# A change to a kernel

A Trainium2 kernel in raw Bass. Each change is traced through the code before it is run; then its result is given, and at the end why.

## The inputs

From the reference program:

~~~python
kernel_name = 'mk_prb_d1_jaxref_r4_495c89'
~~~

The reference program's inputs, by name, type and shape:

~~~text
L0_attn_x: float32 [4, 1024, 512]
L0_attn_log_decay: float32 [16]
L0_attn_Wq: float32 [512, 512]
L0_attn_Wk: float32 [512, 512]
L0_attn_Wv: float32 [512, 512]
L0_attn_Wo: float32 [512, 512]
L0_attn_Wg1: float32 [512, 32]
L0_attn_Wg2: float32 [32, 512]
L0_attn_norm_w: float32 [512]
L0_ffn_Wg: float32 [512, 8]
L0_ffn_w1: float32 [8, 512, 2048]
L0_ffn_w2: float32 [8, 2048, 512]
~~~

## The kernel

This version passes the check below. Parts that the changes do not touch are left out, as marked.

~~~python
from contextlib import ExitStack
import concourse.bass as bass
import numpy as np
from concourse import mybir
F32 = mybir.dt.float32
F32R = mybir.dt.float32r
BF16 = mybir.dt.bfloat16
I32 = mybir.dt.int32
U32 = mybir.dt.uint32
ALU = mybir.AluOpType
ACT = mybir.ActivationFunctionType
AX = mybir.AxisListType
P = 128
BATCH, SEQ, D = 4, 1024, 512
# ... lines 15 to 17 left out
DT = D // P
HEADS, HD = 16, 32
HPG = P // HD
GROUPS = HEADS // HPG
TPG = 4
GT = TPG * P
SUPERS = TILES // TPG
ATTN_UNITS = SUPERS * GROUPS
WSET = ("q", "k", "v", "o")
EPS = 1e-5
EXPERTS, TOP, FF = 8, 2, 2048
CAP = -(-5 * TOKENS * TOP // (4 * EXPERTS))
SLOT_TILES = CAP // P
FT = FF // P
FPC = 4
FCHUNKS = FT // FPC
QUADS = P // 32
BLOCKS = [4, 1, 1, 4]
LAST = len(BLOCKS) - 1
SPARES = LAST - 1
MAIN = (BLOCKS[0] + BLOCKS[LAST]) * P
FIRST = [sum(BLOCKS[:j]) for j in range(len(BLOCKS))]
COLUMN = [0, MAIN // P, MAIN // P + 1, BLOCKS[0]]
BY_ACT = [(n + 1) // 2 for n in BLOCKS]
BY_DVE = [n // 2 for n in BLOCKS]
REC = 2 + EXPERTS
PAD_ROWS = max(BLOCKS) * P
# ... lines 45 to 48 left out
def build(nc, x, log_decay, wq, wk, wv, wo, wg1, wg2, norm_w, w_route, w1, w2, out):
    assert sum(BLOCKS) * P == CAP and CAP % P == 0 and set(BLOCKS[1:LAST]) == {1}
    xn_dram = nc.dram_tensor("xn_rows", (TOKENS, D), F32, kind="Internal").ap()
# ... lines 52 to 57 left out
    main_cols, spare_cols = slice(0, MAIN // P), slice(MAIN // P, SLOT_TILES)
    with ExitStack() as ctx:
# ... lines 60 to 65 left out
        xg = sb("gathered", [P, 2, D])
        slot_rec = sb("slot_rec", [P, SLOT_TILES, REC])
        gather_base = sb("gather_base", [P, SLOT_TILES])
        first_row = sb("first_row", [P, BLOCKS[0]], I32)
# ... lines 70 to 73 left out
        slot_gate = sb("slot_gate", [P, SLOT_TILES])
# ... lines 75 to 78 left out
        for n in "vqk":
            w_hi[n], w_lo[n] = (asb(f"w{n}_{part}", [P, DT, D], F32R) for part in ("hi", "lo"))
# ... lines 81 to 83 left out
        GATE_HI, GATE_LO = slice(0, HD), slice(HD, 2 * HD)
        LOG_HI, LOG_LO = slice(2 * HD, 2 * HD + EXPERTS), slice(2 * HD + EXPERTS, 2 * (HD + EXPERTS))
        LOG_BOTH = slice(LOG_HI.start, LOG_LO.stop)
        logitsT = asb("logitsT", [LOG_BOTH.stop, GT])
        g2_parts = asb("wg2_parts", [P, D], F32R)
# ... lines 89 to 97 left out
        before = asb("before", [P, P], BF16)
# ... lines 99 to 112 left out
        v = asb("v", [P, TPG, D])
        update = asb("update", [P, TPG, P])
# ... lines 115 to 138 left out
        x_res = asb("x_res", [P, TPG, D])
        y_attn = asb("y_attn", [P, 2, D])
        w_hi["o"], w_lo["o"] = (asb(f"wo_{part}", [P, DT, D], F32R) for part in ("hi", "lo"))
        loading = ExitStack()
        attn_raw = sb("attn_raw", [P, UNITS, D], F32, loading)
# ... lines 144 to 146 left out
        xn = asb("xn", [P, TPG, D])
        x_in = asb("x_in", [P, TPG, D])
        small_raw = asb("small_raw", [P, DT, HD + EXPERTS])
        g2_raw = asb("wg2_raw", [P, D])
        g2_hi = asb("wg2_hi", [P, D], F32R)
# ... lines 152 to 160 left out
        def ffn_chunk(c):
            for name, parts in (("w1_hi", w1_hi), ("w1_lo", w1_lo), ("w2_hi", w2_hi), ("w2_lo", w2_lo)):
                parts[c] = esb(f"{name}{c}", [P, FPC, D], F32R)
        ffn_chunk(0)
        xT_hi, xT_lo = [], []
        for j, n in enumerate(BLOCKS):
# ... lines 167 to 170 left out
        h_hi = [esb(f"h_hi{i}", [P, max(BLOCKS) * P], F32R) for i in range(2)]
        h_lo = [esb(f"h_lo{i}", [P, max(BLOCKS) * P], F32R) for i in range(2)]
        raw = esb("raw_weights", [P, UNITS, D])
        y = esb("y", [P, max(BLOCKS), D])
        x_blocks = esb("x_blocks", [P, D])
        experts_only.close()
        banks = [ctx.enter_context(nc.psum_tensor(f"bank{i}", [P, D], F32)) for i in range(8)]
        proj, sc, o_bank, t_bank = banks[0:2], banks[2:6], banks[6], banks[7]
        y_bank, xt_bank, h_bank = [banks[0], banks[1], banks[6], banks[7]], banks[2:4], banks[4:6]
# ... lines 180 to 182 left out
        LOGITS, COUNTS = slice(0, TPG * 2 * EXPERTS), slice(TPG * 2 * EXPERTS, (3 * TPG + 1) * EXPERTS)
        names = """decays_loaded decay_cols_made small_loaded norm_col_halved consts_made tables_made tables_masked decay_made carry_zero diff_ready
# ... lines 185 to 195 left out
            ffn_hi ffn_lo y_done y_by_act y_by_dve""".split()
        names += [f"{n}{j}" for j in range(1, LAST) for n in ("spare_h_done", "spare_h_ready", "spare_turned",
                  "spare_hi_made", "spare_lo_made", "spare_y_done", "spare_y_by_act")]
        S = {n: sem(n) for n in names}
# ... lines 200 to 205 left out
        first_gathered = [sem(f"first_gathered{i}") for i in range(BLOCKS[0])]
        x_gathered = [sem(f"x_gathered{i}") for i in range(2)]
        y_added = [sem(f"y_added{i}") for i in range(max(BLOCKS))]
# ... lines 209 to 216 left out
        def expert_blocks(eng, e, main, spare, skipped, used=None):
# ... lines 218 to 225 left out
            main(LAST)
        def turns(j, follows):
            if j == 0:
                tiles = [(i, nj) for nj in range(1, LAST + 1) for i in range(BLOCKS[nj])]
                return dict(zip(range(5, FT, 2), tiles))
            if j == LAST and follows:
                return dict(zip(range(6, FT, 3), [(i, 0) for i in range(BLOCKS[0])]))
            return {}
        def main_added(counts, e, j):
            return (counts[0] + counts[LAST]) * e + (counts[0] if j else 0)
        HELD = 4
        def held(e, j, f):
            return e == EXPERTS - 1 and j == LAST and f >= FT - HELD
# ... lines 239 to 244 left out
        def evicted(e, j):
            done = [("y_by_act", main_added(BY_ACT, e, j)), ("y_by_dve", main_added(BY_DVE, e, j))]
            return done + [(f"spare_y_by_act{k}", e + (0 < k < j)) for k in range(1, LAST)]
        def split_units(j, f, follows):
            if j == 0 and f < 8:
                return [(0, 8 + 3 * f + i) for i in range(3)]
            if j == LAST and follows and 5 <= f < 13:
# ... lines 252 to 257 left out
        def unit_source(e, u):
            c, i = u // 8, u % 8
            if i < FPC:
                return w1[e].rearrange("(q t d) f -> t q d f", q=QUADS, t=DT)[i, :, :, c * D:(c + 1) * D]
# ... lines 262 to 272 left out
        def gate_bank(u):
            return proj[0] if u < ATTN_UNITS - 1 else proj[1]
# ... lines 275 to 287 left out
        def _(sp):
# ... lines 289 to 330 left out
            for u in range(ATTN_UNITS):
# ... lines 332 to 337 left out
                if u == ATTN_UNITS - GROUPS:
# ... lines 339 to 380 left out
            for i, s in enumerate(y_added):
                sp.wait_ge(s, 16 * EXPERTS * sum(n > i for n in BLOCKS))
        @block.gpsimd
        def _(pool):
# ... lines 385 to 422 left out
            def decayed_k(u):
# ... lines 424 to 427 left out
                g_.tensor_tensor(by_chunk(kdT[:, :])[:, 0:n, :], by_chunk(kT[:, :])[:, 0:n, :],
                                 k_decay[:, u % GROUPS, :].unsqueeze(1).to_broadcast([P, n, P]), ALU.mult).then_inc(S["kdT_ready"], 1)
            def decayed_q(u):
# ... lines 431 to 433 left out
                g_.tensor_tensor(by_chunk(qdT[:, :]), by_chunk(qT[:, :]), decay_cols(q_decay[:, u % GROUPS, :]),
                                 ALU.mult).then_inc(S["qd_ready"], 1)
# ... lines 436 to 444 left out
            for j, n in enumerate(BLOCKS):
                const(g_.iota(slot_rec[:, COLUMN[j]:COLUMN[j] + n, 0:1].rearrange("p j o -> p (j o)"),
# ... lines 447 to 450 left out
            for i in range(SPARES):
                rows = slice(MAIN + i * P, MAIN + (i + 1) * P)
                parts.append((COLUMN[1 + i] * REC, by_expert[:, rows, :].rearrange("e p r -> p e r")))
# ... lines 454 to 458 left out
            pool.dma_start(out[TOKENS:TOKENS + PAD_ROWS, :].rearrange("(i p) d -> p i d", p=P),
                           y_attn[:, 0:1, :].to_broadcast([P, PAD_ROWS // P, D])).then_inc(S["pads_init"], 16)
# ... lines 461 to 471 left out
            def first_gathers():
# ... lines 473 to 475 left out
                for i in range(BLOCKS[0]):
# ... lines 477 to 479 left out
            norm_scale(2)
            norm_scale(3)
            for u in range(ATTN_UNITS):
                g, i = u // GROUPS, u % GROUPS
                if i == 0:
                    pool.wait_ge(S["scored"], u + 1)
                    for t, r in ROUTES[:2]:
                        route(g, t, r)
                if u < ATTN_UNITS - 1:
                    decayed_k(u + 1)
                if i < 2:
                    for t, r in ROUTES[2 + 3 * i:5 + 3 * i]:
                        route(g, t, r)
                if u > 0:
                    head_scales(u - 1)
                if u < ATTN_UNITS - 1:
                    decayed_q(u + 1)
                if i == 1 and 0 < g < SUPERS - 1:
                    norm_scale(2 * (g + 1) + 1)
                if i == GROUPS - 1 and g < SUPERS - 1:
                    if g < SUPERS - 2:
                        norm_scale(2 * (g + 2))
                if u == ATTN_UNITS - 3:
                    first_gathers()
            def gather(e, j, only=None):
                for i in range(BLOCKS[j]) if only is None else only:
                    nth, col = FIRST[j] + i, COLUMN[j] + i
                    if e > 0 or nth >= BLOCKS[0] + 2:
                        wait(pool, ("x_turned", SLOT_TILES * e + nth - 1))
                    for q in range(QUADS):
                        pool.indirect_dma_start(xg[:, nth % 2, q * P:(q + 1) * P], None, xn_pieces,
                                                bass.IndirectOffsetOnAxis(ap=gather_row[:, col, q:q + 1], axis=0),
                                                bounds_check=QUADS * TOKENS - 1, oob_is_err=False).then_inc(x_gathered[nth % 2], 16)
            def scatter(e, j):
                for i in range(BLOCKS[j]):
                    if 0 < j < LAST:
                        pool.wait_ge(S[f"spare_y_by_act{j}"], e + 1)
                    else:
                        written = main_added(BY_DVE if i % 2 else BY_ACT, e, j) + i // 2 + 1
                        wait(pool, ("y_by_dve" if i % 2 else "y_by_act", written))
                    col = COLUMN[j] + i
                    pool.indirect_dma_start(out[:, :], bass.IndirectOffsetOnAxis(ap=add_row[:, col:col + 1], axis=0),
                                            y[:, i, :], None, compute_op=ALU.add).then_inc(y_added[i], 16)
            def confirm(e, j):
                for i in range(BLOCKS[j]):
                    uses = [sum(n > i for n in BLOCKS[:k]) for k in (j + 1, len(BLOCKS))]
                    wait(pool, (y_added[i], 16 * uses[1] * e + 16 * uses[0]))
                pool.sem_inc(S["adds_over"], 1)
            head_scales(ATTN_UNITS - 1)
            for s in y_stored:
                pool.wait_ge(s, 16 * TILES // 2)
            pool.wait_ge(S["pads_init"], 16)
            pool.wait_ge(S["gather_rows_ready"], 1)
            for e in range(EXPERTS):
                for j in range(1, LAST + 1):
                    gather(e, j)
                pool.wait_ge(S["add_rows_ready"], e + 1)
                for j in range(LAST):
                    scatter(e, j)
                    if j < LAST - 1:
                        confirm(e, j)
                if e < EXPERTS - 1:
                    pool.wait_ge(S["gather_rows_ready"], e + 2)
                    gather(e + 1, 0, (0, 1))
                confirm(e, LAST - 1)
                if e < EXPERTS - 1:
                    gather(e + 1, 0, (2, 3))
                scatter(e, LAST)
                if e < EXPERTS - 1:
                    confirm(e, LAST)
        @block.scalar
        def _(act):
            a = nc.scalar
            act.wait_ge(S["decay_cols_made"], HPG)
            act.wait_ge(S["consts_made"], 2)
            for i in range(GROUPS):
                a.activation(k_decay[:, i, :], cols_left[:, :], ACT.Exp, scale=ld_col[:, i:i + 1])
                a.activation(q_decay[:, i, :], cols_past[:, :], ACT.Exp, scale=ld_col[:, i:i + 1])
            a.activation(chunk_decay[:, :], ld_col[:, :], ACT.Exp, scale=float(P)).then_inc(S["decay_made"], 1)
            def decay_tables(heads):
                act.wait_ge(S["diff_ready"], 1)
                for h in heads:
                    a.activation(intra_decay[:, h, :], diff[:, :], ACT.Exp, scale=ld_row[:, h:h + 1]).then_inc(S["tables_made"], 1)
# ... lines 563 to 568 left out
            def weights_high(n, ts=range(DT)):
                if n == "o":
                    act.wait_ge(S["norm_col_halved"], 1)
                for t in ts:
                    u = WSET.index(n) * DT + t
                    act.wait_ge(attn_raw_loaded[u % UNITS], 16 * (u // UNITS + 1))
                    scale = norm_col[:, t:t + 1] if n == "o" else 1.0
                    a.activation(w_hi[n][:, t, :], attn_raw[:, u % UNITS, :], ACT.Copy, scale=scale).then_inc(S["attn_w_hi"], 1)
# ... lines 577 to 584 left out
            def silu_v(t):
                act.wait_ge(S["v_projected"], t + 1)
                a.activation(v[:, t % TPG, :], v_bank(t)[:, :], ACT.Silu).then_inc(S["v_ready"], 1)
            def copy_logits(g):
                act.wait_ge(S["small_projected"], g + 1)
                a.copy(logitsT[LOG_BOTH, :], small_bank(g)[LOG_BOTH, :]).then_inc(S["logits_copied"], 1)
            def gate_high(g):
                act.wait_ge(S["small_projected"], g + 1)
                a.copy(g1T_parts[0:HD, :], small_bank(g)[0:HD, :])
                a.copy(g1T_parts[HD:2 * HD, :], small_bank(g)[0:HD, :]).then_inc(S["g1_hi_made"], 1)
            def split_high(e, u):
                act.wait_ge(raw_loaded[u % UNITS], 16 * (FPC * e + u // UNITS + 1))
                if e == 0 and u == 0:
                    act.wait_ge(S["v_projected"], TILES)
                if e == 0 and u == FPC:
                    act.wait_ge(S["q_projected"], ATTN_UNITS)
                if e == 0 and u == UNITS:
                    act.wait_ge(S["y_ready"], TILES)
                    for s in y_stored:
                        act.wait_ge(s, 16 * TILES // 2)
                a.copy(unit_parts(u)[0], raw[:, u % UNITS, :]).then_inc(S["ffn_hi"], 1)
            def oT_high(u):
                act.wait_ge(S["normed_ready"], u + 1)
                act.wait_ge(S["attn_w_lo"], WEIGHT_UNITS)
                wait(act, ("out_projected", TPG * (u // GROUPS)))
                a.copy(oT_hi[:, u % GROUPS, :], normed[:, :]).then_inc(S["oT_hi_made"], 1)
            def square(u):
                act.wait_ge(S["gated_turned"], u + 1)
                a.activation(squares_of(u), turned_of(u), ACT.Square).then_inc(S["squared"], 1)
            weights_high("q", (0, 1))
            xnT_high(0)
            weights_high("q", (2,))
            xnT_high(1)
            weights_high("q", (3,))
            for t in range(2, TPG):
                xnT_high(t)
            weights_high("k")
            act.wait_ge(S["small_loaded"], 16 * 7)
            a.copy(small_parts[:, :, GATE_HI], small_raw[:, :, 0:HD]).then_inc(S["small_hi"], 1)
            a.copy(small_parts[:, :, LOG_HI], small_raw[:, :, HD:]).then_inc(S["small_hi"], 1)
            decay_tables(range(HPG, 2 * HPG))
            weights_high("v")
            a.copy(g2_hi[:, :], g2_raw[:, :]).then_inc(S["small_hi"], 1)
            copy_logits(0)
            gate_high(0)
            decay_tables(range(2 * HPG, HEADS))
            silu_q(0)
            silu_k(0)
            for t in range(TPG - 1):
                silu_v(t)
            weights_high("o")
            silu_v(TPG - 1)
            def first_high(i):
                act.wait_ge(S["x_turned"], i + 1)
                a.copy(xT_hi[0][:, :, i * P:(i + 1) * P],
                       first_bank[i][:, :].rearrange("p (t c) -> p t c", t=DT)).then_inc(S["xT_hi_made"], 1)
            def turned_high(m, j, i):
                act.wait_ge(S["x_turned"], m + 1)
                a.copy(token_cols(xT_hi[j], i), by_k_tile(x_blocks)).then_inc(S["xT_hi_made"], 1)
            def copy_kd(u):
                act.wait_ge(S["kd_turned"], u + 1)
                n = carried_chunks(u)
                a.copy(kd[:, 0:n, :], by_chunk(t_bank[:, :])[:, 0:n, :]).then_inc(S["kd_ready"], 1)
            copy_kd(0)
            for u in range(ATTN_UNITS):
                g, i = u // GROUPS, u % GROUPS
                act.wait_ge(S["gate_projected"], u + 1)
                wait(act, ("gated_ready", u))
                a.activation(tanh_g[:, :], gate_bank(u)[:, :], ACT.Tanh, scale=0.5).then_inc(S["tanh_ready"], 1)
                if u > 0:
                    square(u - 1)
                if u < ATTN_UNITS - 1:
                    silu_k(u + 1)
                    silu_q(u + 1)
                if i == 2 and g < SUPERS - 1:
                    for j in range(TPG):
                        xnT_high(TPG * (g + 1) + j)
                if i == GROUPS - 1 and g < SUPERS - 1:
                    copy_logits(g + 1)
                if u < ATTN_UNITS - 1:
                    copy_kd(u + 1)
                if 1 < u < ATTN_UNITS - 1:
                    oT_high(u - 2)
                if u == ATTN_UNITS - 2:
                    for n in range(FPC, UNITS):
                        split_high(0, n)
                if i == GROUPS - 1 and g < SUPERS - 1:
                    gate_high(g + 1)
                    for j in range(TPG):
                        silu_v(TPG * (g + 1) + j)
                if u == ATTN_UNITS - GROUPS:
                    for n in range(FPC):
                        split_high(0, n)
            for i in range(3):
                first_high(i)
            oT_high(ATTN_UNITS - 3)
            square(ATTN_UNITS - 1)
            oT_high(ATTN_UNITS - 2)
            first_high(3)
            oT_high(ATTN_UNITS - 1)
            def expert(e, follows):
                def rows_out(j):
                    for i in range(0, BLOCKS[j], 2):
                        col = COLUMN[j] + i
                        done = (f"spare_y_done{j}", e + 1) if 0 < j < LAST else ("y_done", main_added(BLOCKS, e, j) + i + 1)
                        act.wait_ge(S["add_rows_ready"], e + 1)
                        wait(act, done, ("adds_over", len(BLOCKS) * e + j))
                        a.activation(y[:, i, :], y_bank[i][:, :], ACT.Copy, scale=slot_gate[:, col:col + 1]
                                     ).then_inc(S[f"spare_y_by_act{j}" if 0 < j < LAST else "y_by_act"], 1)
                def main(j):
                    n, turn = BLOCKS[j], turns(j, follows)
                    for f in range(FT):
                        act.wait_ge(S["h_done"], main_count(e, j) + f + 1)
                        a.activation(h_parts(e, j, f)[0][:, 0:n * P], h_bank[f % 2][:, 0:n * P], ACT.Relu).then_inc(S["h_hi_ready"], 1)
                        if f in turn:
                            i, nj = turn[f]
                            turned_high(SLOT_TILES * e + SLOT_TILES * (nj == 0) + FIRST[nj] + i, nj, i)
                        for de, u in split_units(j, f, follows):
                            split_high(e + de, u)
                        if j == 0 and f == 9:
                            act.wait_ge(S["rec_loaded"], 32 * (e + 1))
                            wait(act, ("add_rows_ready", e))
                            a.activation(slot_exp[:, :, :], slot_rec[:, :, 1:], ACT.Exp).then_inc(S["exp_ready"], 1)
                    rows_out(j)
                def spare(j):
                    for c in range(FCHUNKS + 1):
                        if c < FCHUNKS:
                            act.wait_ge(S[f"spare_h_done{j}"], FCHUNKS * e + c + 1)
                            a.activation(xg[:, c % 2, :], h_bank[c % 2][:, :], ACT.Relu).then_inc(S[f"spare_h_ready{j}"], 1)
                        if c > 0:
                            wait(act, (f"spare_turned{j}", FCHUNKS * e + c))
                            a.copy(h_hi[(c - 1) % 2][:, :], xt_bank[(c - 1) % 2][:, :]).then_inc(S[f"spare_hi_made{j}"], 1)
                    rows_out(j)
                expert_blocks(act, e, main, spare, (("spare_h_ready", FCHUNKS), ("spare_hi_made", FCHUNKS), ("spare_y_by_act", 1)))
            for e in range(EXPERTS):
                expert(e, e < EXPERTS - 1)
        @block.vector
        def _(dve):
            v_ = nc.vector
            steps = [0]
            def step(instruction):
                steps[0] += 1
                instruction.then_inc(S["dve_step"], 1)
                dve.wait_ge(S["dve_step"], steps[0])
            def norm_pair(pair):
                j = pair % 2 * 2
                for i in (j, j + 1):
                    dve.wait_ge(x_in_loaded[i], 16 * (pair // 2 + 1))
# ... lines 733 to 737 left out
            def normalise(t):
# ... lines 739 to 741 left out
                v_.tensor_scalar(xn[:, j, :], x_in[:, j, :], moments[:, j, 0:1], rstd[:, j:j + 1],
                                 ALU.subtract, ALU.mult).then_inc(S["xn_ready"], 1)
            def xnT_low(t):
                j = t % TPG
                cols = slice(j * P, (j + 1) * P)
                dve.wait_ge(S["xnT_hi_made"], t + 1)
                v_.tensor_tensor(xnT_lo[:, :, cols], turned_xn(t), xnT_hi[:, :, cols].bitcast(F32), ALU.subtract).then_inc(S["xnT_lo_made"], 1)
            def weights_low(n, ts=range(DT)):
                for t in ts:
                    u = WSET.index(n) * DT + t
                    dve.wait_ge(S["attn_w_hi"], u + 1)
                    hi = w_hi[n][:, t, :].bitcast(F32)
                    if n == "o":
                        ins = v_.scalar_tensor_tensor(w_lo[n][:, t, :], attn_raw[:, u % UNITS, :], norm_col[:, t:t + 1], hi,
                                                      ALU.mult, ALU.subtract)
                    else:
                        ins = v_.tensor_tensor(w_lo[n][:, t, :], attn_raw[:, u % UNITS, :], hi, ALU.subtract)
                    ins.then_inc(S["attn_w_lo"], 1)
# ... lines 760 to 764 left out
            def mask(u, rs):
                dve.wait_ge(S["scored"], u + 1)
                dve.wait_ge(S["tables_masked"], min(u + 1, 2))
                for r in rs:
                    v_.tensor_tensor(by_chunk(scores[:, r, :]), by_chunk(sc[r][:, :]),
                                     decay_cols(intra_decay[:, u % GROUPS * HPG + r, :]), ALU.mult).then_inc(S["masked"], 1)
            def mean_square(u):
                dve.wait_ge(S["squared"], u + 1)
                step(v_.tensor_reduce(sum_sq[:, :], squares_of(u).rearrange("p (b e) -> p b e", e=HD), AX.X, ALU.add))
                v_.tensor_scalar(mean_sq[:, u % 2, :], sum_sq[:, :], 1.0 / (4 * HD), EPS, ALU.mult, ALU.add).then_inc(S["mean_sq_ready"], 1)
# ... lines 775 to 798 left out
            def read_counts(g):
                dve.wait_ge(S["counted"], g + 1)
                dve.wait_ge(S["carry_zero"], 1)
                counts = o_bank[:, COUNTS].rearrange("p (t e) -> p t e", e=EXPERTS)
                step(v_.tensor_tensor(place_of[:, :, :], counts[:, 0:TPG, :],
                                      taken[:, :].unsqueeze(1).to_broadcast([P, TPG, EXPERTS]), ALU.add))
                v_.tensor_tensor(taken[:, :], counts[:, TPG, :], taken[:, :], ALU.add).then_inc(S["counts_read"], 1)
            def give_slots(g):
                step(v_.tensor_tensor(place_sel[:, :, :, :], chosen[:, :, :, :],
                                      place_of[:, :, :].unsqueeze(2).to_broadcast([P, TPG, TOP, EXPERTS]), ALU.mult))
                step(v_.tensor_reduce(place[:, :, :], place_sel[:, :, :, :], AX.X, ALU.add))
                v_.tensor_scalar(over[:, :, :], place[:, :, :], float(CAP), float(DROPPED), ALU.is_ge, ALU.mult)
                step(v_.scalar_tensor_tensor(slot_f[:, :, :], chosen_no[:, :, :], float(CAP), place[:, :, :], ALU.mult, ALU.add))
                v_.tensor_tensor(slot_no[:, :, :], slot_f[:, :, :], over[:, :, :], ALU.add).then_inc(S["slots_ready"], 1)
            def states(u):
# ... lines 814 to 819 left out
                step(v_.tensor_tensor(update[:, 0:n, :], by_chunk(t_bank[:, :])[:, 0:n, :],
                                      same_head[:, :].unsqueeze(1).to_broadcast([P, n, P]), ALU.mult))
                if g % 2 == 0:
                    step(v_.scalar_tensor_tensor(state[:, 2, :], update[:, 0, :], decay, update[:, 1, :], ALU.mult, ALU.add))
                    step(v_.scalar_tensor_tensor(state[:, 3, :], state[:, 2, :], decay, update[:, 2, :], ALU.mult, ALU.add))
                    last = v_.scalar_tensor_tensor(carry[:, i, :], state[:, 3, :], decay, update[:, 3, :], ALU.mult, ALU.add)
                else:
                    step(v_.scalar_tensor_tensor(state[:, 1, :], carry[:, i, :], decay, update[:, 0, :], ALU.mult, ALU.add))
                    step(v_.scalar_tensor_tensor(state[:, 2, :], state[:, 1, :], decay, update[:, 1, :], ALU.mult, ALU.add))
                    last = v_.scalar_tensor_tensor(state[:, 3, :], state[:, 2, :], decay, update[:, 2, :], ALU.mult, ALU.add)
                last.then_inc(S["states_ready"], 1)
            def gate_output(u):
                dve.wait_ge(S["attended"], u + 1)
                dve.wait_ge(S["tanh_ready"], u + 1)
                v_.scalar_tensor_tensor(gated[:, :], tanh_g[:, :], 1.0, o_bank[:, :], ALU.add, ALU.mult).then_inc(S["gated_ready"], 1)
            def turn_gated(u):
                dve.wait_ge(S["gated_ready"], u + 1)
                v_.transpose(turned_of(u), gated[:, :]).then_inc(S["gated_turned"], 1)
            def scale_heads(u):
                dve.wait_ge(S["head_scale_ready"], u + 1)
                step(v_.tensor_tensor(squares_of(u).rearrange("p (b e) -> p b e", e=HD),
                                      turned_of(u).rearrange("p (b e) -> p b e", e=HD),
                                      head_scale[:, u % 2, :].unsqueeze(2).to_broadcast([P, TPG * HPG, HD]), ALU.mult))
# ... lines 843 to 856 left out
            def first_rows():
                dve.wait_ge(S["rec_loaded"], 32)
                v_.tensor_scalar(first_row[:, :], slot_rec[:, COLUMN[0]:COLUMN[0] + BLOCKS[0], 0], float(TOKENS - 1), None,
                                 ALU.min).then_inc(S["first_rows_ready"], 1)
            def first_low(i):
                dve.wait_ge(S["xT_hi_made"], i + 1)
                part = slice(i * P, (i + 1) * P)
                v_.tensor_tensor(xT_lo[0][:, :, part], first_bank[i][:, :].rearrange("p (t c) -> p t c", t=DT),
                                 xT_hi[0][:, :, part].bitcast(F32), ALU.subtract).then_inc(S["xT_lo_made"], 1)
            def gather_rows(e):
                dve.wait_ge(S["rec_loaded"], 32 * (e + 1))
                step(v_.tensor_scalar(gather_base[:, :], slot_rec[:, :, 0], float(TOKENS - 1), float(QUADS), ALU.min, ALU.mult))
# ... lines 869 to 873 left out
            def turn_gathered(m, j, i):
                slot = (FIRST[j] + i) % 2
                uses = m // SLOT_TILES * (SLOT_TILES // 2) + (FIRST[j] + i) // 2 + 1 - BLOCKS[0] // 2
# ... lines 877 to 883 left out
                                 ALU.subtract).then_inc(S["xT_lo_made"], 1)
            dve.wait_ge(S["consts_made"], 3)
            v_.tensor_scalar(diff[:, :], diff[:, :], 0.0, None, ALU.max).then_inc(S["diff_ready"], 1)
            v_.memset(taken[:, :], 0.0).then_inc(S["carry_zero"], 1)
            dve.wait_ge(S["decays_loaded"], 16)
            for h in range(HPG):
                rows = slice(h * HD, (h + 1) * HD)
                heads = ld_row[rows, :].rearrange("p (g h) -> p h g", h=HPG)
                v_.tensor_copy(ld_col[rows, :], heads[:, h, :]).then_inc(S["decay_cols_made"], 1)
            norm_pair(0)
            norm_pair(1)
            for t in range(TPG):
                normalise(t)
            weights_low("q", (0,))
            xnT_low(0)
            weights_low("q", (1,))
            for t in range(1, TPG):
                xnT_low(t)
            weights_low("q", (2, 3))
            weights_low("k")
            dve.wait_ge(S["small_hi"], 2)
            v_.tensor_tensor(small_parts[:, :, GATE_LO], small_raw[:, :, 0:HD], small_parts[:, :, GATE_HI].bitcast(F32),
                             ALU.subtract).then_inc(S["small_lo"], 1)
            v_.tensor_tensor(small_parts[:, :, LOG_LO], small_raw[:, :, HD:], small_parts[:, :, LOG_HI].bitcast(F32),
                             ALU.subtract).then_inc(S["small_lo"], 1)
            weights_low("v")
            dve.wait_ge(S["small_hi"], 3)
            for i in range(HPG):
                rows = slice(i * HD, (i + 1) * HD)
                hi = g2_hi[rows, :].bitcast(F32)
                if i == 1:
                    ins = v_.tensor_tensor(g2_parts[rows, :], g2_raw[rows, :], hi, ALU.subtract)
                else:
                    ins = v_.tensor_copy(g2_parts[rows, :], hi)
                ins.then_inc(S["small_lo"], 1)
            v_.tensor_scalar(norm_col[:, :], norm_col[:, :], 0.5, None, ALU.mult).then_inc(S["norm_col_halved"], 1)
            gate_low(0)
            read_logits(0)
            choose(0)
            norm_pair(2)
            norm_pair(3)
            read_counts(0)
            give_slots(0)
            weights_low("o")
            for u in range(ATTN_UNITS):
                g, i = u // GROUPS, u % GROUPS
                if u < ATTN_UNITS - 1:
                    states(u)
                    mask(u, range(HPG))
                else:
                    mask(u, range(HPG))
                    turn_gated(u - 1)
                    states(u)
                if u == 0:
                    for t in range(TPG, 2 * TPG):
                        normalise(t)
                if u > 0:
                    mean_square(u - 1)
                if u > 1:
                    scale_heads(u - 2)
                    turn_back(u - 2)
                if i == 2 and g < SUPERS - 1:
                    for j in range(TPG):
                        xnT_low(TPG * (g + 1) + j)
                elif u > 1:
                    oT_low(u - 2)
                if u == ATTN_UNITS - 1:
                    first_low(0)
                if i == GROUPS - 1 and g < SUPERS - 1:
                    gate_low(g + 1)
                gate_output(u)
                if u != ATTN_UNITS - 2:
                    turn_gated(u)
                if i == 2 and g < SUPERS - 1:
                    oT_low(u - 2)
                if i == 1 and g > 0:
                    add_residual(TPG * (g - 1), proj[0])
                    if g == SUPERS - 1:
                        first_rows()
                    if g < SUPERS - 1:
                        norm_pair(2 * (g + 1) + 1)
                    add_residual(TPG * (g - 1) + 1, proj[1])
                    if g == SUPERS - 1:
                        for n in range(FPC):
                            split_low(0, n)
                    add_residual(TPG * (g - 1) + 2, proj[0])
                    add_residual(TPG * (g - 1) + 3, proj[1])
                    if g < SUPERS - 1:
                        normalise(TPG * (g + 1) + 2)
                        normalise(TPG * (g + 1) + 3)
                    else:
                        first_used = spares_of(dve, 0)
                if i == GROUPS - 1 and g < SUPERS - 1:
                    read_logits(g + 1)
                    choose(g + 1)
                    if g < SUPERS - 2:
                        norm_pair(2 * (g + 2))
                    read_counts(g + 1)
                    give_slots(g + 1)
                    if g == SUPERS - 2:
                        v_.tensor_scalar(spare_used[:, 0, :], taken[0:1, :], float(MAIN), None, ALU.is_gt)
                        v_.tensor_scalar(spare_used[:, 1, :], taken[0:1, :], float(MAIN + P), None, ALU.is_gt).then_inc(S["spare_known"], 1)
                    else:
                        normalise(TPG * (g + 2))
                        normalise(TPG * (g + 2) + 1)
            scale_heads(ATTN_UNITS - 2)
            turn_back(ATTN_UNITS - 2)
            mean_square(ATTN_UNITS - 1)
            oT_low(ATTN_UNITS - 2)
            for i in range(1, BLOCKS[0] - 1):
                first_low(i)
            split_low(0, FPC)
            split_low(0, FPC + 1)
            first_low(BLOCKS[0] - 1)
            scale_heads(ATTN_UNITS - 1)
            turn_back(ATTN_UNITS - 1)
            oT_low(ATTN_UNITS - 1)
            for n in range(FPC + 2, UNITS):
                split_low(0, n)
            def add_last_residuals(js):
                for j in js:
                    wait(dve, ("out_projected", TILES - TPG + j + 1), (x_res_loaded[j], 16 * SUPERS))
                    v_.tensor_tensor(x_res[:, j, :], last_out_bank[j][:, :], x_res[:, j, :], ALU.add).then_inc(S["y_ready"], 1)
            def expert(e, follows):
                def main(j):
                    n, turn = BLOCKS[j], turns(j, follows)
                    for f in range(FT):
                        if e == j == f == 0:
                            add_last_residuals(LAST_Y[:3])
                        dve.wait_ge(S["h_hi_ready"], main_count(e, j) + f + 1)
                        hi, lo = h_parts(e, j, f)
                        v_.scalar_tensor_tensor(lo[:, 0:n * P], h_bank[f % 2][:, 0:n * P], 0.0,
                                                hi[:, 0:n * P].bitcast(F32), ALU.max, ALU.subtract).then_inc(S["h_lo_ready"], 1)
                        if e == j == f == 0:
                            add_last_residuals(LAST_Y[3:])
                        if f in turn:
                            i, nj = turn[f]
                            turn_gathered(SLOT_TILES * e + SLOT_TILES * (nj == 0) + FIRST[nj] + i, nj, i)
                            turned_low(SLOT_TILES * e + SLOT_TILES * (nj == 0) + FIRST[nj] + i, nj, i)
                        for de, u in split_units(j, f, follows):
                            split_low(e + de, u)
                        if e == j == 0 and f == 1:
                            gather_rows(0)
                        if j == 0 and f == 10:
                            dve.wait_ge(S["exp_ready"], e + 1)
                            wait(dve, ("adds_over", len(BLOCKS) * e))
                            step(v_.tensor_reduce(slot_sum[:, :], slot_exp[:, :, 1:], AX.X, ALU.add))
                            step(v_.reciprocal(slot_sum[:, :], slot_sum[:, :]))
                            step(v_.tensor_tensor(slot_gate[:, :], slot_sum[:, :], slot_exp[:, :, 0], ALU.mult))
                            v_.tensor_copy(add_row[:, :], slot_rec[:, :, 0]).then_inc(S["add_rows_ready"], 1)
                        if j == LAST and f == 0 and follows:
                            wait(dve, *[(s, 16 * QUADS * (SLOT_TILES // 2 * (e + 1) - BLOCKS[0] // 2)) for s in x_gathered])
                            gather_rows(e + 1)
                    for i in range(1, n, 2):
                        col = COLUMN[j] + i
                        dve.wait_ge(S["y_done"], main_added(BLOCKS, e, j) + i + 1)
                        wait(dve, ("adds_over", len(BLOCKS) * e + j))
                        v_.tensor_scalar(y[:, i, :], y_bank[i][:, :], slot_gate[:, col:col + 1], None, ALU.mult).then_inc(S["y_by_dve"], 1)
                def spare(j):
                    for c in range(FCHUNKS):
                        dve.wait_ge(S[f"spare_hi_made{j}"], FCHUNKS * e + c + 1)
                        v_.tensor_tensor(h_lo[c % 2][:, :], xt_bank[c % 2][:, :], h_hi[c % 2][:, :].bitcast(F32),
                                         ALU.subtract).then_inc(S[f"spare_lo_made{j}"], 1)
                expert_blocks(dve, e, main, spare, (("spare_lo_made", FCHUNKS),), None if e else first_used)
            for e in range(EXPERTS):
                expert(e, e < EXPERTS - 1)
        @block.tensor
        def _(pe):
            mm = nc.tensor.matmul
            def product(dest, left, right, k_tiles=1, at=lambda ap, t: ap, at_r=None, between=lambda i: None):
                at_r = at_r or at
                passes = [(0, 0), (0, 1), (1, 0)]
                n = k_tiles * len(passes)
                i = 0
                for t in range(k_tiles):
                    for l, r in passes:
                        last = mm(dest, at(left[l], t), at_r(right[r], t), start=(i == 0), stop=(i == n - 1))
                        i += 1
                        between(i)
                return last
            def turn(dest, source, tiles):
                for t in range(tiles):
                    last = nc.tensor.transpose(dest[:, t * P:(t + 1) * P], source[:, t * P:(t + 1) * P], ident[:, :])
                return last
            slab = lambda ap, t: ap[:, t, :]
            xnT, oT = (xnT_hi, xnT_lo), (oT_hi, oT_lo)
            def project(n, u, bank, done, between=lambda i: None):
                cols = slice(u % GROUPS * P, (u % GROUPS + 1) * P)
                product(bank[:, :], (w_hi[n], w_lo[n]), xnT, DT, lambda ap, t: ap[:, t, cols], slab,
                        between).then_inc(S[done], 1)
            def project_v(t, between=lambda i: None):
                cols = slice(t % TPG * P, (t % TPG + 1) * P)
                product(v_bank(t)[:, :], xnT, (w_hi["v"], w_lo["v"]), DT, lambda ap, s: ap[:, s, cols], slab,
                        between).then_inc(S["v_projected"], 1)
            def project_small(g):
                for t in range(DT):
                    for part in xnT:
                        last = mm(small_bank(g)[0:LOG_BOTH.stop, :], small_parts[:, t, :], part[:, t, :],
# ... lines 1082 to 1092 left out
            def score(u):
# ... lines 1094 to 1096 left out
                if u % GROUPS == GROUPS - 1 and u < ATTN_UNITS - 1:
                    pe.wait_ge(S["xnT_lo_made"], TPG * (u // GROUPS + 1) + 2)
                for c in range(TPG):
                    part = slice(c * P, (c + 1) * P)
                    for r in range(HPG):
                        rows = slice(r * HD, (r + 1) * HD)
# ... lines 1103 to 1113 left out
            def count(g):
# ... lines 1115 to 1119 left out
                for j in range(TPG):
                    part = slice(first + (j + 1) * EXPERTS, first + (TPG + 1) * EXPERTS)
# ... lines 1122 to 1129 left out
            def project_gate(u):
                cols = slice(u % GROUPS * P, (u % GROUPS + 1) * P)
                mm(gate_bank(u)[:, :], g2_parts[:, cols], g1T_parts[:, :], start=True, stop=True).then_inc(S["gate_projected"], 1)
            def update_states(u):
# ... lines 1134 to 1137 left out
                for c in range(carried_chunks(u)):
                    for r in range(HPG):
                        rows = slice(r * HD, (r + 1) * HD)
# ... lines 1141 to 1143 left out
            def attend(u):
# ... lines 1145 to 1154 left out
                for c in range(first, TPG):
                    part = slice(c * P, (c + 1) * P)
                    mm(o_bank[:, part], before_chunk[c], qdT[:, part], start=(c == first), stop=False, skip_group_check=True)
                pe.wait_ge(S["masked"], HPG * (u + 1))
                for c in range(TPG):
                    part = slice(c * P, (c + 1) * P)
                    for r in range(HPG):
                        rows = slice(r * HD, (r + 1) * HD)
# ... lines 1163 to 1165 left out
            def project_out(j, bank, ks, start, stop, last_ready=None):
                part = slice(j * P, (j + 1) * P)
# ... lines 1168 to 1175 left out
            def turn_first(i):
                pe.wait_ge(first_gathered[i], 16)
                pe.wait_ge(S["masked"], HPG * (ATTN_UNITS - 1) + sc.index(first_bank[i]) + 1)
                for t in range(DT):
                    for q in range(QUADS):
                        rows, first = slice(q * HD, (q + 1) * HD), q * P + t * HD
# ... lines 1182 to 1216 left out
            for u in range(ATTN_UNITS - 1):
# ... lines 1218 to 1268 left out
            u = ATTN_UNITS - 1
# ... lines 1270 to 1291 left out
            def finish_out():
                pe.wait_ge(S["oT_lo_made"], ATTN_UNITS)
                for j in range(TPG):
                    project_out(j, last_out_bank[j], (GROUPS - 1,), False, True)
            def expert(e, follows):
# ... lines 1297 to 1300 left out
                def main(j):
                    n = BLOCKS[j]
                    xT = (xT_hi[j], xT_lo[j])
                    def up(f):
# ... lines 1305 to 1307 left out
                        cols = slice(f % FPC * P, (f % FPC + 1) * P)
                        product(h_bank[f % 2][:, 0:n * P], (w1_hi[c], w1_lo[c]), xT, DT,
                                lambda ap, t: ap[:, t, cols], lambda ap, t: ap[:, t, :]).then_inc(S["h_done"], 1)
                    def down_part(f, i):
                        part, c = slice(i * P, (i + 1) * P), f // FPC
                        hi, lo = h_parts(e, j, f)
                        for l, (hx, wx) in enumerate(((hi, w2_hi), (hi, w2_lo), (lo, w2_hi))):
                            last = mm(y_bank[i][:, :], hx[:, part], wx[c][:, f % FPC, :],
                                      start=(f == 0 and l == 0), stop=(f == FT - 1 and l == 2))
                        if f == FT - 1:
                            last.then_inc(S["y_done"], 1)
# ... lines 1319 to 1344 left out
                def spare(j):
                    pe.wait_ge(S["xT_lo_made"], SLOT_TILES * (e + 1))
                    for c in range(FCHUNKS + 2):
# ... lines 1348 to 1353 left out
                        if c > 1:
# ... lines 1355 to 1358 left out
                            for f in range(FPC):
                                part = slice(f * P, (f + 1) * P)
                                for l, (hx, wx) in enumerate(((h_hi, w2_hi), (h_hi, w2_lo), (h_lo, w2_hi))):
                                    last = mm(y_bank[0][:, :], hx[d % 2][:, part], wx[d][:, f, :],
# ... lines 1363 to 1369 left out
def kernel(**inputs):
# ... lines 1371 to 1379 left out
    args.append(nc.dram_tensor("out_rows", (TOKENS + PAD_ROWS, D), F32, kind="ExternalOutput").ap())
    build(nc, *args)
    r = _run(nc, [arrays], core_ids=[0])
    return r.results[0]["out_rows"][:TOKENS].reshape(BATCH, SEQ, D)
~~~

## The check

Each version is built for the chip and then run in the instruction-level simulator with its race detector on. The run must end, and the outputs must be finite and agree with the reference within bounds. A version can fail by a data race, a semaphore race, a deadlock, NaN or inf, wrong values, a read of memory that it has not written, or a refusal by the build. The simulator fills memory that was never written with NaN and refuses most reads of bytes that still belong to an earlier tile. The race detector takes semaphore waits and drains, with what follows from them, as order. Queue order serves between TensorE's matmuls and transposes, except in the row-tile case below; on another engine it does not order a compute instruction's write after an earlier compute instruction's read, whatever the distance. It also counts as data races, when nothing orders them, two engines on one PSUM bank and 32-partition quadrant, reads included; two matmuls from different row tiles of one tiling mode into one bank and quadrant; and two Pool instructions in which different Q7 cores both read or both write the same 16 partitions, the cores being counted from each operand's start partition. A wait on an engine's compute instruction covers its earlier compute instructions. Most reads of SBUF or PSUM bytes last written under another tensor's name are refused, padding included.

## Change 1, to the kernel above

~~~diff
--- before.py
+++ after.py
@@ -517,6 +517,8 @@
                     else:
                         written = main_added(BY_DVE if i % 2 else BY_ACT, e, j) + i // 2 + 1
                         wait(pool, ("y_by_dve" if i % 2 else "y_by_act", written))
+                        if e == EXPERTS - 1 and j == LAST and i == BLOCKS[j] - 1:
+                            pool.wait_ge(S["y_by_act"], main_added(BY_ACT, e, j) + BY_ACT[j] + 1)
                     col = COLUMN[j] + i
                     pool.indirect_dma_start(out[:, :], bass.IndirectOffsetOnAxis(ap=add_row[:, col:col + 1], axis=0),
                                             y[:, i, :], None, compute_op=ALU.add).then_inc(y_added[i], 16)
@@ -691,6 +693,11 @@
                         wait(act, done, ("adds_over", len(BLOCKS) * e + j))
                         a.activation(y[:, i, :], y_bank[i][:, :], ACT.Copy, scale=slot_gate[:, col:col + 1]
                                      ).then_inc(S[f"spare_y_by_act{j}" if 0 < j < LAST else "y_by_act"], 1)
+                    if e == EXPERTS - 1 and j == LAST:
+                        i, half = BLOCKS[j] - 1, slice(D // 2, D)
+                        act.wait_ge(S["y_done"], main_added(BLOCKS, e, j) + i + 1)
+                        a.activation(y[:, i, half], y_bank[i][:, half], ACT.Copy, scale=slot_gate[:, COLUMN[j] + i:COLUMN[j] + i + 1]
+                                     ).then_inc(S["y_by_act"], 1)
                 def main(j):
                     n, turn = BLOCKS[j], turns(j, follows)
                     for f in range(FT):
@@ -1038,7 +1045,9 @@
                         col = COLUMN[j] + i
                         dve.wait_ge(S["y_done"], main_added(BLOCKS, e, j) + i + 1)
                         wait(dve, ("adds_over", len(BLOCKS) * e + j))
-                        v_.tensor_scalar(y[:, i, :], y_bank[i][:, :], slot_gate[:, col:col + 1], None, ALU.mult).then_inc(S["y_by_dve"], 1)
+                        cols = slice(0, D // 2 if e == EXPERTS - 1 and j == LAST and i == n - 1 else D)
+                        v_.tensor_scalar(y[:, i, cols], y_bank[i][:, cols], slot_gate[:, col:col + 1], None,
+                                         ALU.mult).then_inc(S["y_by_dve"], 1)
                 def spare(j):
                     for c in range(FCHUNKS):
                         dve.wait_ge(S[f"spare_hi_made{j}"], FCHUNKS * e + c + 1)
~~~

### Trace

1. The hunks, in order.
 - Pool `scatter`: for `e == EXPERTS - 1`, `j == LAST`, `i == 3`, one more wait is added, on `y_by_act`.
 - Scalar `rows_out`: for the same block, a wait on `y_done` and an activation from `y_bank[3][:, 256:512]` to `y[:, 3, 256:512]`, incrementing `y_by_act`.
 - Vector `main`: for the same block and `i == 3`, the `tensor_scalar` narrows to columns 0:256 of `y_bank[3]` and `y[:, 3]`; it still increments `y_by_dve`.

2. Does the new Pool wait have a reachable value? BLOCKS is [4, 1, 1, 4], so BY_ACT is [2, 1, 1, 2] and BY_DVE is [2, 0, 0, 2]. With e = 7, `main_added(BY_ACT, 7, 3)` is 4*7 + 2 = 30, and the wait is for 30 + 2 + 1 = 33. The scalar engine makes 4 increments per expert, 32 over eight experts, plus the added one: 33. The earlier waits of that block are 31 for i = 0 and 32 for i = 2, met by the first two activations on the same in-order queue. No deadlock arises here.

3. Does the added increment upset another counter of `y_by_act`? `evicted(e, j)` uses `main_added(BY_ACT, e, j)` for e up to 7, at most 30 at j = 3. The extra increment is the 33rd, after every such target. No wait is satisfied early by it, since all increments come from one engine in queue order.

4. Does the scalar engine read finished sums? `act.wait_ge(S["y_done"], main_added(BLOCKS, e, j) + i + 1)` is 8*7 + 4 + 3 + 1 = 64. `down_part` increments `y_done` once per tile at f == 15, eight per expert, 64 in all. The new read therefore follows every matmul of bank `y_bank[3]`. The scale `slot_gate[:, COLUMN[3] + 3]` is column 7, made before `add_rows_ready` reaches 8, which the i = 0 trip already waited for. Values are right.

5. Are the bytes of `y[:, 3]` free to be written? The i = 0 trip of `rows_out` waits for `adds_over` at 4*7 + 3 = 31, which `confirm(7, LAST - 1)` supplies after the earlier scatters. The two halves, 0:256 and 256:512, are disjoint in SBUF, and Pool waits for both `y_by_dve` and `y_by_act` before the scatter. The SBUF side is ordered.

6. Operands: an ACTIVATE from fp32 PSUM with a [P, 1] scale, and a `tensor_scalar` from PSUM to SBUF, are the forms that the loop already used, at a 1024-byte offset that is aligned for fp32. Shapes are [128, 256] on both sides.

7. The remaining question is the bank. `y_bank = [banks[0], banks[1], banks[6], banks[7]]`, so `y_bank[3]` is `banks[7]`: 512 fp32, exactly one 2 KiB bank. The scalar engine reads its columns 256:512 and the vector engine its columns 0:256, both over all 128 partitions, so all four quadrants are shared. Is there an order between the two reads?
 - The scalar read waits for `y_done` 64 and follows its own i = 0 and i = 2 activations.
 - The vector read waits for `y_done` at 56 + 4 + 3 + 1 = 64 and `adds_over` 31, and follows its own i = 1 read.
 Neither side waits for an increment made by the other after its read: the scalar code has no wait on `y_by_dve`, and the vector code has none on `y_by_act`. The only waiter on both is Pool, after both reads. Both are released by the same `y_done` value 64.

8. Does the column split separate them? The Trainium skill's PSUM page states that two engines in one bank and 32-partition quadrant collide, ScalarE-read with VectorE-read included, also on disjoint columns of the bank. The check counts reads too. Before the change each `y_bank[i]` was read by one engine only, i even by scalar and i odd by vector, so this pairing is new.

9. Weighing: counts, values, SBUF order and legality hold. The unordered pair of reads of `banks[7]` is present in the last block on every run, whichever engine gets there first, since no semaphore path joins them. The forecast is a PSUM bank conflict reported as a data race, at the end of expert 7's last block.

Verdict before the run: it fails with a data race (chance of passing: 4 in 100).

### Result

The version failed with a data race.

~~~text
PsumBankConflict: PSUM bank conflict (core 0): DVE READ(bank7) and the earlier Activation READ(bank7) both use PSUM bank 7, partitions 0-31, and nothing orders them: the earlier instruction is Activation instruction #984 and engine DVE is only synchronized with Activation instructions through #981.
Prior Instruction I-5795 : ACT Activation wait:S[y_done]>=64 out=[dt.float32@y_set+1792:[[2048, 128], [1, 256]]] in=[dt.float32@bank7_set+256:[[512, 128], [1, 256]], 0, dt.float32@slot_gate_set+7:[[10, 128], [1, 1]], 0] func=ActivationFunctionType.Copy  update:S[y_by_act]++1
Current Instruction I-9810 : DVE TensorScalarPtr wait:S[adds_over]>=31 out=[dt.float32@y_set+1536:[[2048, 128], [1, 256]]] in=[dt.float32@bank7_set:[[512, 128], [1, 256]], dt.float32@slot_gate_set+7:[[10, 128], [1, 1]]] op0=AluOpType.mult reverse0=False op1=AluOpType.bypass reverse1=False apply_transpose=False is_tensor_scalar_addr=False is_scalar_tensor_tensor=False is_tensor_tensor_scan=False negate_second_output=False  update:S[y_by_dve]++1
~~~

## Trying a fix

Step 7 found it: Activation #984, the added half read of bank 7, and DVE's I-9810 are unordered; DVE knows Activation only through #981. A repair needs one wait between these reads; the scalar side can take it, since no vector wait depends on its last increment.

~~~diff
--- before.py
+++ after.py
@@ -696,4 +696,5 @@
                     if e == EXPERTS - 1 and j == LAST:
                         i, half = BLOCKS[j] - 1, slice(D // 2, D)
+                        act.wait_ge(S["y_by_dve"], main_added(BY_DVE, e, j) + BY_DVE[j])
                         act.wait_ge(S["y_done"], main_added(BLOCKS, e, j) + i + 1)
                         a.activation(y[:, i, half], y_bank[i][:, half], ACT.Copy, scale=slot_gate[:, COLUMN[j] + i:COLUMN[j] + i + 1]
~~~

The scalar half read now waits for `y_by_dve` at 4*7 + 2 + 2 = 32, the increment of the vector half read, so the two reads of bank 7 are ordered. That vector read needs only `y_done` 64 and `adds_over` 31, neither of which depends on the added activation, so no cycle arises. Pool still receives 32 and 33. The split remains. The remaining risk is a fault behind the first, which the counts make unlikely. Chance of passing: 95 in 100.

The patched version passed the check.

The run confirms that ordering the two half reads clears the report with the split and both joint counts kept; the patched version was not run on a chip. It cures the fault: the added wait for `y_by_dve` at 32 puts the scalar read after the vector read. It gives up the overlap of the two halves of bank 7, which the bank forbids anyway. The wait could as well stand before the vector half read, on `y_by_act` at 33, and by the same rule halves split at a quadrant boundary of the partitions would need no wait between the reads; neither form was run.

## Why change 1 failed

The deciding rule stands in the check and on the Trainium skill's PSUM page: two engines on one PSUM bank and 32-partition quadrant conflict unless something orders them, reads and disjoint columns included. Before the change, each bank had one reader in these evacuation lines, so no two reads needed an order.

On a chip, overlapping reads raise `PSUM_COLLISION` and mostly return wrong data (skill page); this kernel was not run on one.

The trace in hindsight. Step 8 decided it, with step 7's finding that no semaphore path joins the two readers. The message prints the `y_done` wait of 64 on the Activation only; the vector side's 64 comes from the code.

The recounts of steps 2, 4 and 5 hold: `y_by_act` 33, `y_done` 64, slot column 7, `adds_over` 31. Step 7's "The only waiter on both is Pool" rests partly on left-out lines: `evicted` lists both semaphores and its callers are not printed, but its targets reach at most 30 each for `e` up to 7, below the 33 and 32 of the two half reads.

The first result settles the doubt whether some unseen wait joined the reads: none did. The patched version's pass bears out that their missing order was the fault, and that step 2's count of 33 can be reached with the halves in sequence.

To carry over. When a PSUM evacuation is split between ScalarE and VectorE, check that the two parts lie in different banks or different 32-partition quadrants, or that waits, directly or through another engine, put one read after the other; disjoint columns of one bank do not separate them, and a later joint wait by the consumer does not order them.
